# A change to a kernel

A Trainium2 kernel in raw Bass. Each change is traced through the code before it is run; then its result is given, and at the end why.

## The inputs

The reference program's inputs, by name, type and shape:

~~~text
x: float32 [8, 512, 256]
ctx_1024: float32 [8, 1601, 256]
L0_attn_past_kv: float32 [16, 16, 16]
L0_attn_W_qkv: float32 [256, 768]
L0_attn_gn_weight: float32 [16]
L0_attn_gn_bias: float32 [16]
L0_xattn_Wq: float32 [256, 256]
L0_xattn_bq: float32 [256]
L0_xattn_Wk: float32 [256, 256]
L0_xattn_bk: float32 [256]
L0_xattn_Wv: float32 [256, 256]
L0_xattn_bv: float32 [256]
L0_xattn_Wo: float32 [256, 256]
L0_xattn_bo: float32 [256]
L0_ffn_gate_w: float32 [8, 256]
L0_ffn_lb_bias: float32 [8]
L0_ffn_expert_gate_w: float32 [8, 128, 256]
L0_ffn_expert_up_w: float32 [8, 128, 256]
L0_ffn_expert_down_w: float32 [8, 256, 128]
L0_ffn_shared_gate_w: float32 [256, 256]
L0_ffn_shared_up_w: float32 [256, 256]
L0_ffn_shared_down_w: float32 [256, 256]
~~~

## The kernel

This version passes the check below. Parts that the changes do not touch are left out, as marked.

~~~python
from contextlib import ExitStack
import numpy as np
import concourse.bass as bass
from concourse import mybir
F32 = mybir.dt.float32
BF16 = mybir.dt.bfloat16
F32R = mybir.dt.float32r
ALU = mybir.AluOpType
ACT = mybir.ActivationFunctionType
AX = mybir.AxisListType
P = 128
B, T, D, H = 8, 512, 256, 16
HD = D // H
TT = T // P
KT = D // P
HT = P // HD
NT = B * TT
S = 1601
SC = -(-S // P)
# ... lines 20 to 29 left out
        def sb(name, shape, dt=F32):
            return ctx.enter_context(nc.sbuf_tensor(name, shape, dt))
        def sem(name):
            return ctx.enter_context(nc.semaphore(name))
        ps = ctx.enter_context(nc.psum_tensor("r_ps", [P, 8, 512], F32))
        ident = sb("r_ident", [P, P])
# ... lines 36 to 49 left out
        xnT = [sb(f"r_xnT{part}", [P, KT, T], F32R) for part in ("_rounded", "_rest")]
# ... lines 51 to 74 left out
        x_loaded, consts = sem("x_loaded"), sem("r_consts")
        filled, drained = sem("r_filled"), sem("r_drained")
# ... lines 77 to 85 left out
        NCONST = 10
# ... lines 87 to 272 left out
            def link(ins):
                steps[0] += 1
                ins.then_inc(link_r, 1)
                dve.wait_ge(link_r, base[0] + steps[0])
# ... lines 277 to 290 left out
            def normalise(b, n):
                dve.wait_ge(std_ready, n)
                link(nc.vector.reciprocal(rstd[:], std[:]))
                for t in range(TT):
                    ins = nc.vector.tensor_scalar(xn[:, t, :], x_all[:, bass.ds(b * TT + t, 1), :].rearrange("p o d -> p (o d)"),
                                                  lmv[:, t, 0:1], rstd[:, t:t + 1], ALU.subtract, ALU.mult)
                ins.then_inc(xn_ready, 1)
# ... lines 298 to 430 left out
G = 4
GH = H // G
KPARTS = [1, 0, 0]
QPARTS = [0, 1, 0]
NB = len(KPARTS)
XR = NB * HD
MR = 2
ROWS = 64
PAIRS = GH // 2
FULL = S // 512
TAIL_AT = FULL * 512 - 1
TAIL = S - TAIL_AT
W_BANKS = 3
# ... lines 444 to 452 stand in the diff
        out += [("tails", g, pair, half) for half in range(2)]
# ... lines 454 to 504 stand in the diff
    with ExitStack() as ctx:
        def sb(name, shape, dt=F32):
            return ctx.enter_context(nc.sbuf_tensor(name, shape, dt))
        def sem(name):
            return ctx.enter_context(nc.semaphore(name))
# ... lines 510 to 515 stand in the diff
        kst = [sb(f"x_kst{g}", [P, PAIRS, S], F32R) for g in range(G)]
        qst = [sb(f"x_qst{g}", [P, PAIRS, T], F32R) for g in range(G)]
        vst = [sb(f"x_vst{g}", [P, SC, GH, HD + 1]) for g in range(G)]
        v_all = sb("x_v_all", [P, SC, D])
# ... lines 520 to 522 left out
        rest = sb("x_rest", [P, 2, 512])
        zero = sb("x_zero", [P, 1])
        probs = sb("x_probs", [P, 4, 2, T])
        ou = sb("x_ou", [P, T])
        o_all = sb("x_o_all", [P, TT, D])
        oT = sb("x_oT", [P, KT, T])
        otmp = ou[:].rearrange("p (n d) -> p n d", n=2)
# ... lines 530 to 541 stand in the diff
        split_step, split_done = sem("split_step"), sem("split_done")
        q_spilled, k_spilled = sem("q_spilled"), [sem(f"k_spilled{f}") for f in range(KT)]
        v_ready = sem("v_ready")
# ... lines 545 to 560 stand in the diff
            split(engine, ops, lambda j: qp[:, f, j, :], b1, f, count, T)
        def split_k(engine, ops, b1, f, i, count):
            c, w = COLS[i]
            if f:
                engine.wait_ge(k_spilled[0], b1 * 16 + 16)
# ... lines 566 to 578 stand in the diff
            for t, name in ((ident, "ident"), (bq, "bq"), (bk, "bk"), (bv, "bv"), (bo, "bo")):
                sp.dma_start(t[:], io[name]).then_inc(consts, 16)
            for t, name in ((wq, "wq"), (wk, "wk"), (wv, "wv"), (wo, "wo")):
                sp.dma_start(t[:], io[name].rearrange("(k p) n -> p k n", p=P)).then_inc(consts, 16)
            def load_ctx(b):
                sp.dma_start(ctxT[:], io["ctxT"][b].rearrange("(k p) c -> p k c", p=P)).then_inc(ctx_loaded, 16)
            def spill_q(b):
                sp.wait_ge(split_done, b * SPLITS + KT)
                sp.dma_start(q_dram[b].rearrange("k j p t -> p (k j) t"),
                             qp[:].bitcast(F32).rearrange("p k j t -> p (k j) t")).then_inc(q_spilled, 16)
            def spill_k(b, f):
                sp.wait_ge(split_done, b * SPLITS + KT + (f + 1) * len(COLS))
                sp.dma_start(k_dram[b, f].rearrange("j p t -> p j t"), kp[:].bitcast(F32)).then_inc(k_spilled[f], 16)
            def load_group(b, g):
                f, lo = g // 2, (g % 2) * GH * HD
                if lo == 0:
                    sp.wait_ge(k_spilled[f], b * 16 + 16)
                    if f == 0:
                        sp.wait_ge(q_spilled, b * 16 + 16)
                for dst, src, parts in ((qst[g], q_dram, QPARTS), (kst[g], k_dram, KPARTS)):
                    for half in range(2):
                        for n, part in enumerate(parts):
                            at = half * ROWS + n * HD
                            rows = src[b, f, part, lo:lo + GH * HD, :].rearrange("(j h d) c -> h d j c", h=2, d=HD)
# ... lines 603 to 615 stand in the diff
            for f in range(KT):
# ... lines 617 to 647 stand in the diff
            batch(B - 1, "last")
        @block.tensor
# ... lines 650 to 656 stand in the diff
                    pe.wait_ge(xn_ready, b1 + 1)
# ... lines 658 to 664 stand in the diff
                elif kind == "k":
                    pe.wait_ge(ctx_loaded, b1 * 16 + 16)
                    c, w = COLS[item[2]]
# ... lines 668 to 670 left out
                elif kind == "v":
                    c0, n = V_RUNS[item[1]]
# ... lines 673 to 677 left out
                elif kind == "max":
                    _, g, pair, half, t, i = item
                    rows = slice(half * ROWS, half * ROWS + XR)
                    m = pe.matmul(o, qst[g][rows, pair, t * P:(t + 1) * P], kst[g][rows, pair, i * 512:(i + 1) * 512],
# ... lines 682 to 721 stand in the diff
                        if not (kind == "first" and g == 0):
                            pe.wait_ge(pv_evac, b * G + g)
                        pe.wait_ge(v_ready, b * 2 * G + 2 * (g + 1))
                    pe.wait_ge(exp_done, b * S_ITEMS + (g * 2 * SC + 2 * (q + 1)))
                    w = min(P, S - q * P)
                    for j in range(GH):
                        slot = (g * 2 * SC + 2 * q + j // 2) % 4
                        m = pe.matmul(ps[32 * j:32 * j + HD + 1, PV, :], vst[g][0:w, q, j, :],
                                      probs[0:w, slot, j % 2, :], start=q == 0, stop=q == SC - 1)
# ... lines 731 to 745 stand in the diff
                    for c in range(SC):
                        w = min(P, S - c * P)
                        for pair in range(2):
                            n = g * 2 * SC + 2 * c + pair
                            if not (kind == "first" and n < 2):
                                pe.wait_ge(exp_done, b * S_ITEMS + (n - 1))
                            for h in range(2):
                                rows = slice(h * ROWS, h * ROWS + XR + MR)
# ... lines 754 to 778 stand in the diff
                        for pair in range(2):
                            n = g * 2 * SC + 2 * c + pair
                            act.wait_ge(s_filled, b * S_ITEMS + (n + 1))
                            if not (kind == "first" and n // 2 < 2):
# ... lines 783 to 791 stand in the diff
            for g in range(G):
                nc.gpsimd.memset(kst[g][:].bitcast(F32), 1.0).then_inc(ones_set, 1)
            for g in range(G):
                nc.gpsimd.memset(vst[g][:], 1.0).then_inc(ones_set, 1)
            def splits(b1, at):
                for f in range(KT):
                    split_q(pool, nc.gpsimd, b1, f, at(("q", f)))
                for f in range(KT):
                    for i in range(len(COLS)):
                        split_k(pool, nc.gpsimd, b1, f, i, at(("k", f, i)))
            def place_v(g):
                for rows, lo, hi in ((P, 0, SC - 1), (S - (SC - 1) * P, SC - 1, SC)):
                    cols = slice(g * GH * HD, (g + 1) * GH * HD)
                    nc.gpsimd.tensor_tensor(
                        vst[g][0:rows, lo:hi, :, 0:HD],
                        v_all[0:rows, lo:hi, cols].rearrange("p c (j d) -> p c j d", d=HD),
# ... lines 808 to 826 stand in the diff
            batch(0, "first")
            with pool.Fori(1, B - 1) as b:
# ... lines 829 to 831 left out
        def _(dve):
            steps, base = [0], [0]
            def link(ins):
                steps[0] += 1
                ins.then_inc(link_x, 1)
                dve.wait_ge(link_x, base[0] + steps[0])
            def normalise(b):
                for t in range(TT):
                    row = bass.ds(b * TT + t, 1)
                    ins = nc.vector.tensor_scalar(
                        xn[:, t, :], x_all[:, row, :].rearrange("p o d -> p (o d)"),
# ... lines 843 to 879 stand in the diff
                elif kind == "tails":
                    _, g, pair, half = item
# ... lines 882 to 892 stand in the diff
                    link(nc.vector.reciprocal(rden[:], o4[:, :, :, HD]))
# ... lines 894 to 935 stand in the diff
            with dve.Fori(1, B - 1) as b:
                base[0] = (b - 1) * X_LINKS + before
                batch(b, "mid")
# ... lines 939 to 948 stand in the diff
HID = E + SH
NG = NT // TT
UNCHOSEN = -1e30
LEAD = 2
SHARED = SH * NG
def feed_forward(nc, x_all, io, out):
    with ExitStack() as ctx:
        def sb(name, shape, dt=F32):
            return ctx.enter_context(nc.sbuf_tensor(name, shape, dt))
        def sem(name):
            return ctx.enter_context(nc.semaphore(name))
        def parts(name, shape):
            return [sb(name + part, shape, F32R) for part in ("_rounded", "_rest")]
        ps = ctx.enter_context(nc.psum_tensor("f_ps", [P, 8, 512], F32))
        GATE, UP, DOWN, MISC = 0, 2, 4, 6
# ... lines 964 to 970 stand in the diff
        raw = sb("f_raw", [P, KT, E * P])
        raw_d = raw[:].rearrange("p k n -> p (k n)").rearrange("p (j d) -> p j d", j=E)
# ... lines 973 to 981 left out
        xnT = parts("f_xnT", [P, KT, NT * P])
# ... lines 983 to 986 left out
        chosen = sb("f_chosen", [P, NT, E])
        total = sb("f_total", [P, NT])
# ... lines 989 to 995 stand in the diff
        consts, stored, link_f = sem("f_consts"), sem("f_stored"), sem("f_link")
        var_ready, std_ready, xn_ready = sem("f_var"), sem("f_std_ready"), sem("f_xn_ready")
        turned, xs_drained, xnT_rounded, xnT_split = sem("turned"), sem("xs_drained"), sem("xnT_rounded"), sem("xnT_split")
        logits_filled, logits_drained = sem("logits_filled"), sem("logits_drained")
        logits_ready, score_ready, sums_ready, off_ready = (sem("logits_ready"), sem("score_ready"),
                                                            sem("sums_ready"), sem("off_ready"))
        sums_filled, off_filled, off_turned = sem("sums_filled"), sem("off_filled"), sem("off_turned")
        ws_loaded, w_loaded, w_rounded, w_split = sem("ws_loaded"), sem("w_loaded"), sem("w_rounded"), sem("w_split")
        wd_scaled = sem("wd_scaled")
        gate_filled, up_filled, silu_done, hid_done = (sem("gate_filled"), sem("up_filled"), sem("silu_done"),
                                                       sem("hid_done"))
        hid_rounded, hid_split, hid_used = sem("hid_rounded"), sem("hid_split"), sem("hid_used")
        down_filled, down_drained = sem("down_filled"), sem("down_drained")
        NCONST = 6
# ... lines 1010 to 1226 left out
        def _(dve):
            steps = [0]
            def link(ins):
                steps[0] += 1
                ins.then_inc(link_f, 1)
                dve.wait_ge(link_f, steps[0])
            def normalise(n):
                for t in range(TT):
                    row = bass.ds(n * TT + t, 1)
                    ins = nc.vector.tensor_scalar(
                        xn[:, t, :], x_all[:, row, :].rearrange("p o d -> p (o d)"),
                        mv[:, row, 0:1].rearrange("p o d -> p (o d)"), rstd[:, row], ALU.subtract, ALU.mult)
                ins.then_inc(xn_ready, 1)
# ... lines 1240 to 1257 left out
            def add_down(n, group, last_number):
                for half in range(2):
# ... lines 1260 to 1264 left out
                    nc.vector.tensor_tensor(xb, xb, ps[:, DOWN + half, :].rearrange("p (t d) -> p t d", t=2),
                                            ALU.add).then_inc(down_drained, 1)
            def moments(n, tiles):
                for t in range(tiles.start, tiles.stop):
                    ins = nc.vector.bn_stats(bst[:, t, :], x_all[:, t, :])
                link(ins)
                for t in range(tiles.start, tiles.stop):
                    ins = nc.vector.bn_aggr(mv[:, t, :], bst[:, t, :])
                link(ins)
# ... lines 1274 to 1279 stand in the diff
            keep_xs(0, True)
            moments(2, ROOTS[1])
            normalise(1)
# ... lines 1283 to 1316 left out
            nc.vector.tensor_scalar(off[:], chosen[:], -UNCHOSEN, UNCHOSEN, ALU.mult, ALU.add).then_inc(off_ready, 1)
# ... lines 1318 to 1321 left out
            link(nc.vector.tensor_tensor(cmp[:], cmp[:], total[:].unsqueeze(2).broadcast_to([P, NT, E]), ALU.mult))
            nc.vector.tensor_reduce(out=sums[:, 0:E], in_=cmp[:].rearrange("p n e -> p e n"), axis=AX.X, op=ALU.add)
            nc.vector.tensor_reduce(out=sums[:, E:2 * E], in_=chosen[:].rearrange("p n e -> p e n"), axis=AX.X,
# ... lines 1325 to 1331 stand in the diff
            link(nc.vector.tensor_scalar(wmean[:, E:2 * E], ps[:, MISC + 1, E:2 * E], 1.0, None, ALU.max))
            link(nc.vector.reciprocal(wmean[:, E:2 * E], wmean[:, E:2 * E]))
            link(nc.vector.tensor_tensor(wmean[:, 0:E], ps[:, MISC + 1, 0:E], wmean[:, E:2 * E], ALU.mult))
            dve.wait_ge(w_loaded, 16 * 3)
            for j in range(E):
                ins = nc.vector.tensor_scalar(raw_d[:, j, :], raw_d[:, j, :], wmean[:, j:j + 1], None, ALU.mult)
            ins.then_inc(wd_scaled, 1)
# ... lines 1339 to 1347 left out
def build(nc, io, out, stage=3):
    with ExitStack() as ctx:
        x_all = ctx.enter_context(nc.sbuf_tensor("x_all", [P, NT, D], F32))
# ... lines 1351 to 1362 left out
def shape_constants(bf16):
# ... lines 1364 to 1372 left out
    return {
# ... lines 1374 to 1376 left out
        "kscale": kscale.astype(f),
        "headmask": (head[:, None] == np.arange(HT)[None, :]).astype(f),
        "blockmask": (head[:, None] == head[None, :]).astype(f),
# ... lines 1380 to 1386 stand in the diff
def kernel(**inputs):
    import ml_dtypes
    import concourse.bacc as bacc
    from concourse.bass_utils import run_bass_kernel_spmd as run
    a = {k: np.asarray(v) for k, v in inputs.items()}
    def rows(v):
# ... lines 1393 to 1426 left out
~~~

## The check

Each version is built for the chip and then run in the instruction-level simulator with its race detector on. The run must end, and the outputs must be finite and agree with the reference within bounds. A version can fail by a data race, a semaphore race, a deadlock, NaN or inf, wrong values, a read of memory that it has not written, or a refusal by the build. The simulator fills memory that was never written with NaN and refuses most reads of bytes that still belong to an earlier tile.

## Change 1, to the kernel above

~~~diff
--- before.py
+++ after.py
@@ -444,9 +444,12 @@
 COLS = [(i * 512, w) for i, w in enumerate(widths(S, 512))]
 V_RUNS = [(0, 2), (2, 2), (4, 2), (6, 2), (8, 2), (10, 1), (11, 1), (12, 1)]
 SPLITS = KT + KT * len(COLS)
-K_CHUNKS = (1, 3, 6, 8)
-V_CHUNKS = ((1, 11), (1, 12), (2, 11), (2, 12), (3, 1), (3, 4), (3, 7), (3, 11))
-def next_group_items(g):
+AHEAD = 4
+SHIFT_CHUNK = SC - 3
+K_CHUNKS = (2, 4, 6, 8)
+V_CHUNKS = ((1, 9), (1, 11), (2, 9), (2, 11), (3, 2), (3, 4), (3, 6), (3, 8))
+BY_ACT = ("xnT", "q", "k", "v", "shift", "oT")
+def maxima_items(g):
     out = []
     for pair in range(PAIRS):
         out += [("max", g, pair, half, t, i) for t in range(TT) for i in range(FULL) for half in range(2)]
@@ -454,51 +457,62 @@
     return out
 def projection_items():
     q = [("xnT", f) for f in range(KT)] + [("q", f) for f in range(KT)]
-    k = [("k", f, i) for f in range(KT) for i in range(len(COLS))]
+    k = [[("k", f, i) for i in range(len(COLS))] for f in range(KT)]
     v = [("v", i) for i in range(len(V_RUNS))]
     return q, k, v
 def work_of(prev, following):
-    plan = [[[] for _ in range(SC)] for _ in range(G)]
+    front = [[[] for _ in range(SC)] for _ in range(G)]
+    mid = [[[] for _ in range(SC)] for _ in range(G)]
     q, k, v = projection_items()
     if prev:
-        plan[0][1].append(("norm", G - 1))
-        plan[0][3] += [("oT", 0), ("oT", 1)]
-        plan[0][5].append(("wo", 0))
-        plan[0][6].append(("wo", 1))
+        mid[0][1].append(("norm", G - 1))
+        mid[0][3] += [("oT", 0), ("oT", 1)]
+        mid[0][5].append(("wo", 0))
+        mid[0][6].append(("wo", 1))
     if following:
-        plan[0][7] += q[0:2]
-        late_q = [(0, 11), (0, 12)]
-        for n, item in enumerate(k):
-            plan[1 + n // len(COLS)][K_CHUNKS[n % len(COLS)]].append(item)
-        for item, (g, c) in zip(q[2:4] + v, late_q + list(V_CHUNKS)):
-            if c != SC - 2:
-                plan[g][c].append(item)
+        mid[0][7] += q[0:2]
+        mid[0][9].append(q[2])
+        mid[0][11].append(q[3])
+        for f in range(KT):
+            for c, item in zip(K_CHUNKS, k[f]):
+                mid[1 + f][c].append(item)
+        for (g, c), item in zip(V_CHUNKS, v):
+            mid[g][c].append(item)
     for g in range(1, G):
-        plan[g][1].append(("norm", g - 1))
+        mid[g][1].append(("norm", g - 1))
     for g in range(G):
         if g < G - 1 or following:
-            todo = next_group_items((g + 1) % G)
-            for c in range(SC - 2):
-                m = 5 if c < 8 else 4
-                plan[g][c] += todo[:m]
-                todo = todo[m:]
+            mid[g][SHIFT_CHUNK].append(("shift", (g + 1) % G))
+    early = 2 * 2 * AHEAD
+    for g in range(G):
+        if g < G - 1 or following:
+            todo = maxima_items((g + 1) % G)
+            if prev or g:
+                todo = todo[early:]
+            for c in range(SC - AHEAD):
+                n = 2 * -(-len(todo) // (2 * (SC - AHEAD - c)))
+                front[g][c] += todo[0:2]
+                mid[g][c] += todo[2:n]
+                todo = todo[n:]
             assert not todo
-            plan[g][SC - 2].append(("shift", (g + 1) % G))
-    if following:
-        for item, (g, c) in zip(q[2:4] + v, late_q + list(V_CHUNKS)):
-            if c == SC - 2:
-                plan[g][c].append(item)
-    return plan
+        if g < G - 2 or following:
+            todo = maxima_items((g + 2) % G)[:early]
+            for c in range(SC - AHEAD, SC):
+                front[g][c] += todo[0:2]
+                mid[g][c] += todo[2:4]
+                todo = todo[4:]
+    return [[(front[g][c], mid[g][c]) for c in range(SC)] for g in range(G)]
 def order(plan):
-    return [item for group in plan for chunk in group for item in chunk]
+    return [item for group in plan for chunk in group for part in chunk for item in part]
 def prologue_items():
     q, k, v = projection_items()
-    return q + k + v + next_group_items(0) + [("shift", 0)]
-N_PRO = len(prologue_items())
-N_FIRST = len(order(work_of(False, True)))
-N_MID = len(order(work_of(True, True)))
-PREV = N_MID - N_FIRST
-X_LINKS = 10
+    return q + k[0] + v + k[1] + maxima_items(0) + [("shift", 0)]
+def drains(items, by_act):
+    return sum((item[0] in BY_ACT) == by_act for item in items)
+PLANS = {"first": work_of(False, True), "mid": work_of(True, True), "last": work_of(True, False)}
+PROLOGUE = prologue_items()
+N_PRO, N_FIRST, N_MID = len(PROLOGUE), len(order(PLANS["first"])), len(order(PLANS["mid"]))
+X_LINKS = 14
 S_ITEMS = 2 * SC * G
 def cross_attention(nc, x_all, ln2, io):
     assert N_MID % W_BANKS == 0
@@ -510,6 +524,7 @@
         ps = ctx.enter_context(nc.psum_tensor("x_ps", [P, 8, 512], F32))
         PV, WORK = 4, 5
         ident = sb("x_ident", [P, P])
+        identr = sb("x_identr", [P, P], F32R)
         wq, wk, wv, wo = (sb("x_w" + n, [P, KT, D]) for n in "qkvo")
         bq, bk = sb("x_bq", [P, KT]), sb("x_bk", [P, KT])
         bv, bo = sb("x_bv", [P, D]), sb("x_bo", [P, D])
@@ -530,12 +545,13 @@
         xn, xnT = o_all, oT
         mx = sb("x_mx", [P, GH, TT, FULL + 1])
         negm = sb("x_negm", [P, TT, GH])
-        mrows = [sb(f"x_mrows{part}", [GH, T], F32R) for part in range(MR)]
+        mparts = sb("x_mparts", [P, TT, GH, MR], F32R)
+        mrows = sb("x_mrows", [GH * MR, T], F32R)
         rden = sb("x_rden", [P, TT, GH])
         k_dram = nc.dram_tensor("k_parts", [B, KT, 2, P, S], F32, kind="Internal").ap()
         q_dram = nc.dram_tensor("q_parts", [B, KT, 2, P, T], F32, kind="Internal").ap()
         consts, ctx_loaded, ones_set = sem("x_consts"), sem("ctx_loaded"), sem("ones_set")
-        filled, drained = sem("w_filled"), sem("w_drained")
+        filled, drained_v, drained_a = sem("w_filled"), sem("w_drained_v"), sem("w_drained_a")
         s_filled, exp_done, pv_used = sem("s_filled"), sem("exp_done"), sem("pv_used")
         pv_evac = sem("pv_evac")
         xn_ready, negm_ready, m_loaded = sem("x_xn_ready"), sem("negm_ready"), sem("m_loaded")
@@ -545,16 +561,29 @@
         kq_loaded = [sem(f"kq_loaded{g}") for g in range(G)]
         link_x = sem("x_link")
         NCONST = 9
-        NSET = 2 * G + 2
-        MLOADS = 16 * GH * MR
+        NSET = 2 * G + 3
+        MLOADS = 16 * GH
         KQ = 16 * 2 * NB * 2
-        plans = {"first": work_of(False, True), "mid": work_of(True, True), "last": work_of(True, False)}
-        def start_of(b):
-            return N_PRO if isinstance(b, int) and b == 0 else b * N_MID + N_PRO - PREV
+        def at_start(b, counted):
+            pro, first, mid = (counted(items) for items in (PROLOGUE, order(PLANS["first"]), order(PLANS["mid"])))
+            return pro if isinstance(b, int) and b == 0 else b * mid + (pro + first - mid)
+        def drained(b, by_act):
+            return at_start(b, lambda items: drains(items, by_act))
+        def after(b, kind, item):
+            items = order(PLANS[kind])
+            by_act = item[0] in BY_ACT
+            return drained(b, by_act) + drains(items[:items.index(item) + 1], by_act)
+        def after0(item):
+            return drains(PROLOGUE[:PROLOGUE.index(item) + 1], item[0] in BY_ACT)
         def bank_of(b, n):
-            return WORK + ((N_PRO if isinstance(b, int) and b == 0 else N_PRO - PREV) + n) % W_BANKS
-        def position(kind, item):
-            return order(plans[kind]).index(item)
+            return WORK + ((N_PRO if isinstance(b, int) and b == 0 else N_PRO + N_FIRST) + n) % W_BANKS
+        def split(engine, ops, dst, b1, n, count, w):
+            engine.wait_ge(drained_a, count)
+            whole = rest[:, n % 2, 0:w]
+            ops.tensor_tensor(dst(0), whole, zero[:].broadcast_to([P, w]), ALU.add).then_inc(split_step, 1)
+            engine.wait_ge(split_step, b1 * SPLITS + (n + 1))
+            ops.tensor_tensor(dst(1), whole, dst(0), ALU.subtract).then_inc(split_done, 1)
+            engine.wait_ge(split_done, b1 * SPLITS + (n + 1))
         def split_q(engine, ops, b1, f, count):
             if not (isinstance(b1, int) and b1 == 0):
                 engine.wait_ge(q_spilled, b1 * 16)
@@ -566,13 +595,6 @@
             elif not (isinstance(b1, int) and b1 == 0):
                 engine.wait_ge(k_spilled[1], b1 * 16)
             split(engine, ops, lambda j: kp[:, j, c:c + w], b1, KT + f * len(COLS) + i, count, w)
-        def split(engine, ops, dst, b1, n, count, w):
-            engine.wait_ge(drained, count)
-            whole = rest[:, n % 2, 0:w]
-            ops.tensor_tensor(dst(0), whole, zero[:].broadcast_to([P, w]), ALU.add).then_inc(split_step, 1)
-            engine.wait_ge(split_step, b1 * SPLITS + (n + 1))
-            ops.tensor_tensor(dst(1), whole, dst(0), ALU.subtract).then_inc(split_done, 1)
-            engine.wait_ge(split_done, b1 * SPLITS + (n + 1))
         block = ctx.enter_context(nc.Block())
         @block.sync
         def _(sp):
@@ -603,13 +625,12 @@
                             sp.dma_start(dst[at:at + HD, :, :].bitcast(F32), rows[half]).then_inc(kq_loaded[g], 16)
             def attended(b, g):
                 sp.wait_ge(s_filled, b * S_ITEMS + (g + 1) * 2 * SC)
-            def load_shift(b, g, done):
-                sp.wait_ge(drained, done)
+            def load_shift(g, done):
+                sp.wait_ge(drained_a, done)
                 for j in range(GH):
-                    for part in range(MR):
-                        at = (j % 2) * ROWS + XR + part
-                        sp.dma_start(qst[g][at:at + 1, j // 2, :].bitcast(F32),
-                                     mrows[part][j:j + 1, :].bitcast(F32)).then_inc(m_loaded, 16)
+                    at = (j % 2) * ROWS + XR
+                    sp.dma_start(qst[g][at:at + MR, j // 2, :].bitcast(F32),
+                                 mrows[j * MR:(j + 1) * MR, :].bitcast(F32)).then_inc(m_loaded, 16)
             load_ctx(0)
             sp.wait_ge(ones_set, NSET)
             spill_q(0)
@@ -617,31 +638,27 @@
                 spill_k(0, f)
                 load_group(0, 2 * f)
                 load_group(0, 2 * f + 1)
-            load_shift(0, 0, N_PRO)
+            load_shift(0, drains(PROLOGUE, True))
             def batch(b, kind):
-                start = start_of(b)
                 if kind != "last":
-                    if kind == "first":
-                        sp.wait_ge(drained, N_PRO)
-                    else:
-                        sp.wait_ge(drained, start)
+                    sp.wait_ge(drained_a, drained(b, True))
                     load_ctx(b + 1)
                 if kind != "first":
                     attended(b - 1, G - 1)
                     load_group(b, G - 1)
                 for g in range(G):
+                    if kind != "last" and g > 1:
+                        attended(b, g - 1)
+                        load_group(b + 1, g - 1)
+                    if g < G - 1 or kind != "last":
+                        load_shift((g + 1) % G, after(b, kind, ("shift", (g + 1) % G)))
                     if kind != "last":
                         if g == 1:
                             spill_q(b + 1)
                             spill_k(b + 1, 0)
-                        if g >= 1:
-                            if g > 1:
-                                attended(b, g - 1)
-                            load_group(b + 1, g - 1)
+                            load_group(b + 1, 0)
                         if g == 2:
                             spill_k(b + 1, 1)
-                    if g < G - 1 or kind != "last":
-                        load_shift(b, (g + 1) % G, start + (position(kind, ("shift", (g + 1) % G)) + 1))
             batch(0, "first")
             with sp.Fori(1, B - 1) as b:
                 batch(b, "mid")
@@ -650,7 +667,11 @@
         def _(pe):
             pe.wait_ge(consts, 16 * NCONST)
             pe.wait_ge(ones_set, NSET)
-            def work(item, bank, b, b1, at):
+            def tail(o, g, pair, half, t):
+                rows = slice(half * ROWS, half * ROWS + XR)
+                return pe.matmul(o[:, t * TAIL:(t + 1) * TAIL], qst[g][rows, pair, t * P:(t + 1) * P],
+                                 kst[g][rows, pair, TAIL_AT:S], start=True, stop=True)
+            def work(item, bank, b1, ready):
                 o = ps[:, bank, :]
                 kind = item[0]
                 if kind == "xnT":
@@ -658,7 +679,7 @@
                     for t in range(TT):
                         m = pe.transpose(o[:, t * P:(t + 1) * P], xn[:, t, item[1] * P:(item[1] + 1) * P], ident[:])
                 elif kind == "q":
-                    pe.wait_ge(drained, at(("xnT", 1)))
+                    pe.wait_ge(drained_a, ready(("xnT", 1)))
                     for kk in range(KT):
                         m = pe.matmul(o, wq[:, kk, item[1] * P:(item[1] + 1) * P], xnT[:, kk, :],
                                       start=kk == 0, stop=kk == KT - 1)
@@ -682,40 +703,48 @@
                                   start=True, stop=True)
                 elif kind == "tails":
                     _, g, pair, half = item
-                    rows = slice(half * ROWS, half * ROWS + XR)
+                    if half == 0:
+                        return
+                    before = ps[:, WORK + (bank - WORK - 1) % W_BANKS, :]
                     for t in range(TT):
-                        m = pe.matmul(o[:, t * TAIL:(t + 1) * TAIL], qst[g][rows, pair, t * P:(t + 1) * P],
-                                      kst[g][rows, pair, TAIL_AT:S], start=True, stop=True)
+                        m0 = tail(before, g, pair, 0, t)
+                        m = tail(o, g, pair, 1, t)
+                    m0.then_inc(filled, 1)
                 elif kind == "shift":
                     for t in range(TT):
-                        m = pe.matmul(o[0:GH, t * P:(t + 1) * P], negm[:, t, :], ident[:], start=True, stop=True)
+                        m = pe.matmul(o[0:GH * MR, t * P:(t + 1) * P], mparts[:, t, :, :], identr[:],
+                                      start=True, stop=True)
                 elif kind == "norm":
                     for t in range(TT):
                         m = pe.transpose(o[:, t * P:(t + 1) * P], ou[:, t * P:(t + 1) * P], ident[:])
                 elif kind == "oT":
-                    pe.wait_ge(drained, at(("norm", G - 1)))
+                    pe.wait_ge(drained_v, ready(("norm", G - 1)))
                     for t in range(TT):
                         m = pe.transpose(o[:, t * P:(t + 1) * P], o_all[:, t, item[1] * P:(item[1] + 1) * P],
                                          ident[:])
                 elif kind == "wo":
-                    pe.wait_ge(drained, at(("oT", 1)))
+                    pe.wait_ge(drained_a, ready(("oT", 1)))
                     for n in range(2):
                         t = 2 * item[1] + n
                         for kk in range(KT):
                             m = pe.matmul(o[:, n * D:(n + 1) * D], oT[:, kk, t * P:(t + 1) * P], wo[:, kk, :],
                                           start=kk == 0, stop=kk == KT - 1)
                 m.then_inc(filled, 1)
-            for n, item in enumerate(prologue_items()):
+            def wait_bank(before, n, v, a):
+                by_act = before[n][0] in BY_ACT
+                pe.wait_ge(drained_a if by_act else drained_v, (a if by_act else v) + drains(before[:n + 1], by_act))
+            for n, item in enumerate(PROLOGUE):
                 if n >= W_BANKS:
-                    pe.wait_ge(drained, n - W_BANKS + 1)
+                    wait_bank(PROLOGUE, n - W_BANKS, 0, 0)
                 if item == ("max", 0, 0, 0, 0, 0):
                     pe.wait_ge(kq_loaded[0], KQ)
                 if item == ("shift", 0):
                     pe.wait_ge(negm_ready, 1)
-                work(item, WORK + n % W_BANKS, 0, 0, lambda i: prologue_items().index(i) + 1)
+                work(item, WORK + n % W_BANKS, 0, after0)
             def batch(b, kind):
-                start = start_of(b)
-                plan = plans[kind]
+                previous = {"first": PROLOGUE, "mid": order(PLANS["mid"]), "last": order(PLANS["mid"])}[kind][-W_BANKS:]
+                before = previous + order(PLANS[kind])
+                base_v, base_a = (drained(b, a) - drains(previous, a) for a in (False, True))
                 k = [0]
                 def values(g, q):
                     if q == 0:
@@ -731,15 +760,14 @@
                     m.then_inc(pv_used, 1)
                 def fill(g, items):
                     for item in items:
-                        nxt = (g + 1) % G
-                        if item == ("max", nxt, 0, 0, 0, 0):
-                            pe.wait_ge(kq_loaded[nxt], (b + (g == G - 1)) * KQ + KQ)
+                        if item[0] == "max" and item[2:] == (0, 0, 0, 0):
+                            pe.wait_ge(kq_loaded[item[1]], (b + (item[1] <= g)) * KQ + KQ)
                         if item[0] == "shift":
                             pe.wait_ge(negm_ready, b * G + (g + 2))
                         if item[0] == "norm":
                             pe.wait_ge(pv_evac, b * G + g)
-                        pe.wait_ge(drained, start + (k[0] - W_BANKS + 1))
-                        work(item, bank_of(b, k[0]), b, b + 1, lambda i: start + (position(kind, i) + 1))
+                        wait_bank(before, k[0], base_v, base_a)
+                        work(item, bank_of(b, k[0]), b + 1, lambda i: after(b, kind, i))
                         k[0] += 1
                 for g in range(G):
                     pe.wait_ge(m_loaded, b * MLOADS * G + MLOADS * (g + 1))
@@ -754,25 +782,70 @@
                                 m = pe.matmul(ps[0:w, 2 * (n % 2) + h, :], kst[g][rows, pair, c * P:c * P + w],
                                               qst[g][rows, pair, :], start=True, stop=True)
                             m.then_inc(s_filled, 1)
-                            if c != SC - 2:
-                                fill(g, plan[g][c][0:2] if pair == 0 else plan[g][c][2:3])
+                            fill(g, PLANS[kind][g][c][pair])
                         if c:
                             values(g, c - 1)
-                        fill(g, plan[g][c] if c == SC - 2 else plan[g][c][3:])
                     values(g, SC - 1)
             batch(0, "first")
             with pe.Fori(1, B - 1) as b:
                 batch(b, "mid")
             batch(B - 1, "last")
-            n = start_of(B - 1) + len(order(plans["last"]))
-            end = [("norm", G - 1), ("oT", 0), ("oT", 1), ("wo", 0), ("wo", 1)]
+            last = order(PLANS["last"])
+            end = last + [("norm", G - 1), ("oT", 0), ("oT", 1), ("wo", 0), ("wo", 1)]
+            base_v, base_a = (drained(B - 1, a) for a in (False, True))
+            def ready(item):
+                by_act = item[0] in BY_ACT
+                return (base_a if by_act else base_v) + drains(end[:end.index(item, len(last)) + 1], by_act)
             pe.wait_ge(pv_evac, B * G)
-            for i, item in enumerate(end):
-                pe.wait_ge(drained, n + i - W_BANKS + 1)
-                work(item, WORK + (n + i) % W_BANKS, B - 1, B, lambda it: n + end.index(it) + 1)
+            for n in range(len(last), len(end)):
+                wait_bank(end, n - W_BANKS, base_v, base_a)
+                work(end[n], bank_of(B - 1, n), B, ready)
         @block.scalar
         def _(act):
+            def work(item, bank, b, b1, kind, count, shifts):
+                o = ps[:, bank, :]
+                later = not (isinstance(b1, int) and b1 == 0)
+                if item[0] == "q":
+                    keep_whole(o, bq[:, item[1]:item[1] + 1], item[1], b1, T, count)
+                elif item[0] == "k":
+                    _, f, i = item
+                    keep_whole(o, bk[:, f:f + 1], KT + f * len(COLS) + i, b1, COLS[i][1], count)
+                elif item[0] == "v":
+                    c0, n = V_RUNS[item[1]]
+                    w = min(P, S - c0 * P)
+                    if c0 == 0 and later:
+                        act.wait_ge(v_ready, b1 * 2 * G)
+                    act.wait_ge(filled, count)
+                    nc.scalar.activation(v_all[0:w, c0:c0 + n, :], o[0:w, 0:n * D].rearrange("p (c d) -> p c d", c=n),
+                                         ACT.Copy).then_inc(drained_a, 1)
+                elif item[0] == "xnT":
+                    if kind == "mid":
+                        act.wait_ge(drained_v, after(b, kind, ("wo", 1)))
+                    act.wait_ge(filled, count)
+                    nc.scalar.activation(xnT[:, item[1], :], o, ACT.Copy).then_inc(drained_a, 1)
+                elif item[0] == "oT":
+                    act.wait_ge(filled, count)
+                    nc.scalar.activation(oT[:, item[1], :], o, ACT.Copy).then_inc(drained_a, 1)
+                elif item[0] == "shift":
+                    if not (isinstance(shifts, int) and shifts == 0):
+                        act.wait_ge(m_loaded, shifts * MLOADS)
+                    act.wait_ge(filled, count)
+                    nc.scalar.activation(mrows[:], o[0:GH * MR, :], ACT.Copy).then_inc(drained_a, 1)
+            def keep_whole(o, bias, n, b1, w, count):
+                if not (isinstance(b1, int) and b1 == 0 and n < 2):
+                    act.wait_ge(split_done, b1 * SPLITS + (n - 1))
+                act.wait_ge(filled, count)
+                nc.scalar.activation(rest[:, n % 2, 0:w], o[:, 0:w], ACT.Identity, bias=bias).then_inc(drained_a, 1)
+            def evacuate(groups):
+                act.wait_ge(pv_used, groups)
+                nc.scalar.activation(ou[:], ps[:, PV, :], ACT.Copy).then_inc(pv_evac, 1)
+            act.wait_ge(consts, 16 * NCONST)
+            for n, item in enumerate(PROLOGUE):
+                if item[0] in BY_ACT:
+                    work(item, WORK + n % W_BANKS, 0, 0, "prologue", n + 1, 0)
             def batch(b, kind):
+                start = at_start(b, len)
+                k = 0
                 for g in range(G):
                     for c in range(SC):
                         w = min(P, S - c * P)
@@ -783,9 +856,30 @@
                                 act.wait_ge(pv_used, b * (S_ITEMS // 2) + (n // 2 - 1))
                             nc.scalar.activation(probs[0:w, n % 4, :, :], ps[0:w, 2 * (n % 2):2 * (n % 2) + 2, :],
                                                  ACT.Exp, scale=HD ** -0.5).then_inc(exp_done, 1)
+                            if c == 0 and pair == 0 and not (kind == "first" and g == 0):
+                                if g == 0:
+                                    tail = order(PLANS["mid"])
+                                    tail = tail[tail.index(("norm", G - 2)) + 1:]
+                                    act.wait_ge(drained_v, drained(b, False) - drains(tail, False))
+                                elif g > 1:
+                                    act.wait_ge(drained_v, after(b, kind, ("norm", g - 2)))
+                                elif kind != "first":
+                                    act.wait_ge(drained_v, after(b, kind, ("wo", 1)))
+                                evacuate(b * (S_ITEMS // 2) + g * SC)
+                            for item in PLANS[kind][g][c][pair]:
+                                if item[0] in BY_ACT:
+                                    work(item, bank_of(b, k), b, b + 1, kind, start + (k + 1), b * G + (g + 1))
+                                k += 1
             batch(0, "first")
-            with act.Fori(1, B) as b:
+            with act.Fori(1, B - 1) as b:
                 batch(b, "mid")
+            batch(B - 1, "last")
+            act.wait_ge(drained_v, after(B - 1, "last", ("norm", G - 2)))
+            evacuate(B * (S_ITEMS // 2))
+            n = len(order(PLANS["last"]))
+            for i, item in enumerate([("norm", G - 1), ("oT", 0), ("oT", 1)]):
+                if item[0] in BY_ACT:
+                    work(item, bank_of(B - 1, n + i), B - 1, B, "end", at_start(B - 1, len) + n + i + 1, 0)
         @block.gpsimd
         def _(pool):
             nc.gpsimd.memset(zero[:], 0.0).then_inc(ones_set, 1)
@@ -808,19 +902,17 @@
                         bv[0:rows, cols].rearrange("p (j d) -> p j d", d=HD).unsqueeze(1).broadcast_to(
                             [rows, hi - lo, GH, HD]), ALU.add).then_inc(v_ready, 1)
             pool.wait_ge(ones_set, NSET)
-            at0 = lambda i: prologue_items().index(i) + 1
-            pool.wait_ge(drained, at0(("v", len(V_RUNS) - 1)))
+            pool.wait_ge(consts, 16 * NCONST)
+            pool.wait_ge(drained_a, after0(("v", len(V_RUNS) - 1)))
             for g in range(G):
                 place_v(g)
             def batch(b, kind):
-                start = start_of(b)
-                at = lambda i: start + (position(kind, i) + 1)
                 if kind != "first":
                     pool.wait_ge(pv_used, b * (S_ITEMS // 2))
                     place_v(G - 1)
                 if kind != "last":
-                    splits(b + 1, at)
-                    pool.wait_ge(drained, at(("v", len(V_RUNS) - 1)))
+                    splits(b + 1, lambda item: after(b, kind, item))
+                    pool.wait_ge(drained_a, after(b, kind, ("v", len(V_RUNS) - 1)))
                     for g in range(G - 1):
                         pool.wait_ge(pv_used, b * (S_ITEMS // 2) + SC * (g + 1))
                         place_v(g)
@@ -843,37 +935,20 @@
                         ln2[:, row, 0:1].rearrange("p o d -> p (o d)"), ln2[:, row, 1:2].rearrange("p o d -> p (o d)"),
                         ALU.subtract, ALU.mult)
                 ins.then_inc(xn_ready, 1)
-            def keep_whole(o, bias, n, b1, w):
-                if not (isinstance(b1, int) and b1 == 0 and n < 2):
-                    dve.wait_ge(split_done, b1 * SPLITS + (n - 1))
-                return nc.vector.tensor_scalar(rest[:, n % 2, 0:w], o[:, 0:w], bias, None, ALU.add)
-            def shift_of(count):
-                dve.wait_ge(drained, count)
-                nc.vector.tensor_reduce(out=negm[:].rearrange("p t j -> p j t"), in_=mx[:], axis=AX.X, op=ALU.max,
-                                        negate=True).then_inc(negm_ready, 1)
-            def work(item, bank, b, b1, count, shifts):
+            def shift_of(count, shifts):
+                dve.wait_ge(drained_v, count)
+                if not (isinstance(shifts, int) and shifts == 0):
+                    dve.wait_ge(m_loaded, shifts * MLOADS)
+                link(nc.vector.tensor_reduce(out=negm[:].rearrange("p t j -> p j t"), in_=mx[:], axis=AX.X, op=ALU.max,
+                                             negate=True))
+                link(nc.vector.tensor_copy(mparts[:, :, :, 0], negm[:]))
+                nc.vector.tensor_tensor(mparts[:, :, :, 1], negm[:], mparts[:, :, :, 0],
+                                        ALU.subtract).then_inc(negm_ready, 1)
+            def work(item, bank, b1, filled_at, count, shifts):
                 o = ps[:, bank, :]
                 kind = item[0]
-                if kind == "shift":
-                    shift_of(count - 1)
-                dve.wait_ge(filled, count)
-                if kind == "xnT":
-                    ins = nc.vector.tensor_copy(xnT[:, item[1], :], o)
-                elif kind == "q":
-                    f = item[1]
-                    ins = keep_whole(o, bq[:, f:f + 1], f, b1, T)
-                elif kind == "k":
-                    _, f, i = item
-                    c, w = COLS[i]
-                    ins = keep_whole(o, bk[:, f:f + 1], KT + f * len(COLS) + i, b1, w)
-                elif kind == "v":
-                    c0, n = V_RUNS[item[1]]
-                    w = min(P, S - c0 * P)
-                    if c0 == 0 and not (isinstance(b1, int) and b1 == 0):
-                        dve.wait_ge(v_ready, b1 * 2 * G)
-                    ins = nc.vector.tensor_copy(v_all[0:w, c0:c0 + n, :],
-                                                o[0:w, 0:n * D].rearrange("p (c d) -> p c d", c=n))
-                elif kind == "max":
+                dve.wait_ge(filled, filled_at)
+                if kind == "max":
                     _, g, pair, half, t, i = item
                     j = 2 * pair + half
                     ins = nc.vector.tensor_reduce(out=mx[:, j, t, i:i + 1], in_=o, axis=AX.X, op=ALU.max)
@@ -882,11 +957,6 @@
                     j = 2 * pair + half
                     ins = nc.vector.tensor_reduce(out=mx[:, j, :, FULL], in_=o[:, 0:TT * TAIL].rearrange("p (t c) -> p t c", t=TT),
                                                   axis=AX.X, op=ALU.max)
-                elif kind == "shift":
-                    if not (isinstance(shifts, int) and shifts == 0):
-                        dve.wait_ge(m_loaded, shifts * MLOADS)
-                    link(nc.vector.tensor_copy(mrows[0][:], o[0:GH, :]))
-                    ins = nc.vector.tensor_tensor(mrows[1][:], o[0:GH, :], mrows[0][:], ALU.subtract)
                 elif kind == "norm":
                     g = item[1]
                     o4 = o.rearrange("p (t j e) -> p t j e", t=TT, j=GH)
@@ -894,42 +964,48 @@
                     ins = nc.vector.tensor_tensor(
                         o_all[:, :, g * GH * HD:(g + 1) * GH * HD].rearrange("p t (j d) -> p t j d", d=HD),
                         o4[:, :, :, 0:HD], rden[:].unsqueeze(3).broadcast_to([P, TT, GH, HD]), ALU.mult)
-                elif kind == "oT":
-                    ins = nc.vector.tensor_copy(oT[:, item[1], :], o)
                 elif kind == "wo":
                     link(nc.vector.tensor_tensor(otmp, o.rearrange("p (n d) -> p n d", n=2),
                                                  bo[:].unsqueeze(1).broadcast_to([P, 2, D]), ALU.add))
                     xb = x_all[:, bass.ds((b1 - 2) * TT + 2 * item[1], 2), :]
                     ins = nc.vector.tensor_tensor(xb, xb, otmp, ALU.add)
-                ins.then_inc(drained, 1)
+                ins.then_inc(drained_v, 1)
                 if kind == "wo":
-                    dve.wait_ge(drained, count)
-                if kind == "q" and isinstance(b1, int) and b1 == 0:
-                    split_q(dve, nc.vector, 0, f, count)
-                if kind == "k" and isinstance(b1, int) and b1 == 0:
-                    split_k(dve, nc.vector, 0, f, i, count)
+                    dve.wait_ge(drained_v, count)
+                if kind == "tails" and item[2:] == (PAIRS - 1, 1):
+                    shift_of(count, shifts)
             dve.wait_ge(consts, 16 * NCONST)
             nc.vector.memset(ps[:, PV, :], 0.0).then_inc(ones_set, 1)
+            nc.vector.tensor_copy(identr[:], ident[:]).then_inc(ones_set, 1)
+            normalise(0)
             dve.wait_ge(ones_set, NSET)
-            normalise(0)
-            for n, item in enumerate(prologue_items()):
-                work(item, WORK + n % W_BANKS, 0, 0, n + 1, 0)
-            def evacuate(groups):
-                dve.wait_ge(pv_used, groups)
-                return nc.vector.tensor_copy(ou[:], ps[:, PV, :]).then_inc(pv_evac, 1)
+            for n, item in enumerate(PROLOGUE):
+                if item[0] == "q":
+                    split_q(dve, nc.vector, 0, item[1], after0(item))
+                elif item[0] == "k":
+                    split_k(dve, nc.vector, 0, item[1], item[2], after0(item))
+                elif item[0] not in BY_ACT:
+                    work(item, WORK + n % W_BANKS, 0, n + 1, after0(item), 0)
             def batch(b, kind):
-                start = start_of(b)
-                plan = plans[kind]
+                start = at_start(b, len)
+                items = order(PLANS[kind])
                 k = 0
                 for g in range(G):
-                    if not (kind == "first" and g == 0):
-                        evacuate(b * (S_ITEMS // 2) + g * SC)
                     for c in range(SC):
                         if g == 0 and c == 5 and kind != "last":
+                            if kind == "mid":
+                                dve.wait_ge(drained_a, after(b, kind, ("oT", 1)))
+                            else:
+                                dve.wait_ge(drained_a, after0(("xnT", 1)))
                             normalise(b + 1)
-                        for item in plan[g][c]:
-                            work(item, bank_of(b, k), b, b + 1, start + (k + 1), b * G + (g + 1))
-                            k += 1
+                        for part in PLANS[kind][g][c]:
+                            for item in part:
+                                if item == ("norm", 0) and kind != "last":
+                                    dve.wait_ge(drained_a, after(b, kind, ("xnT", 1)))
+                                if item[0] not in BY_ACT:
+                                    count = drained(b, False) + drains(items[:k + 1], False)
+                                    work(item, bank_of(b, k), b + 1, start + (k + 1), count, b * G + (g + 1))
+                                k += 1
             batch(0, "first")
             before = steps[0]
             steps[0] = 0
@@ -939,10 +1015,12 @@
             assert steps[0] == X_LINKS, steps[0]
             base[0], steps[0] = before + (B - 2) * X_LINKS, 0
             batch(B - 1, "last")
-            evacuate(B * (S_ITEMS // 2))
-            n = start_of(B - 1) + len(order(plans["last"]))
+            n = len(order(PLANS["last"]))
+            v = at_start(B - 1, lambda items: drains(items, False)) + drains(order(PLANS["last"]), False)
             for i, item in enumerate([("norm", G - 1), ("oT", 0), ("oT", 1), ("wo", 0), ("wo", 1)]):
-                work(item, WORK + (n + i) % W_BANKS, B - 1, B + 1, n + i + 1, 0)
+                if item[0] not in BY_ACT:
+                    v += 1
+                    work(item, bank_of(B - 1, n + i), B + 1, at_start(B - 1, len) + n + i + 1, v, 0)
 E = 8
 TOPK = 2
 SH = 2
@@ -964,7 +1042,7 @@
         ident = sb("f_ident", [P, P])
         identb = sb("f_identb", [P, P], BF16)
         ones = sb("f_ones", [P, P])
-        pickb = sb("f_pickb", [E, E * P], BF16)
+        pickb = sb("f_pickb", [P, E * P], BF16)
         gate_w = sb("f_gate_w", [P, KT, E])
         lb = sb("f_lb", [P, E])
         raw_s = sb("f_raw_s", [P, 3, KT, SH * P])
@@ -989,7 +1067,7 @@
         sums = sb("f_sums", [P, 2 * E])
         wmean = sb("f_wmean", [P, 2 * E])
         off = sb("f_off", [P, NT, E], BF16)
-        offT = sb("f_offT", [E, T], BF16)
+        offT = sb("f_offT", [P, T], BF16)
         act_g = sb("f_act_g", [P, 2, T])
         hid_whole = sb("f_hid_whole", [P, 2, T])
         hid = parts("f_hid", [P, 2, T])
@@ -1274,6 +1352,7 @@
                 nc.vector.tensor_scalar(mv[:, tiles, 1], mv[:, tiles, 1], EPS, None, ALU.add).then_inc(var_ready, 1)
                 dve.wait_ge(std_ready, n)
                 link(nc.vector.reciprocal(rstd[:, tiles], std[:, tiles]))
+            link(nc.vector.memset(offT[:], 0.0))
             moments(1, ROOTS[0])
             normalise(0)
             dve.wait_ge(consts, 16 * NCONST)
@@ -1325,7 +1404,7 @@
                                     op=ALU.add).then_inc(sums_ready, 1)
             def keep_off(n):
                 dve.wait_ge(off_filled, n + 1)
-                nc.vector.tensor_copy(offT[:], ps[0:E, MISC, :]).then_inc(off_turned, 1)
+                nc.vector.tensor_copy(offT[0:E, :], ps[0:E, MISC, :]).then_inc(off_turned, 1)
             keep_off(0)
             add_down(NG - 1, NG - 1, SHARED - 1)
             dve.wait_ge(sums_filled, 1)
@@ -1380,7 +1459,7 @@
         "chunkdecay": (gamma[hs] ** f(P)).astype(f),
         "ones": np.ones((P, P), f),
         "identb": np.eye(P, dtype=bf16),
-        "pickb": (np.arange(E)[:, None] == np.arange(E * P)[None, :] // P).astype(bf16),
+        "pickb": (np.arange(P)[:, None] == np.arange(E * P)[None, :] // P).astype(bf16),
         "meanw": np.full((P, P), 1.0 / P, f),
     }
 STAGE = 3
~~~

### Trace

1. Hunks in order.
- Plan builders: `maxima_items`, `front`/`mid` parts, `AHEAD = 4`, `BY_ACT`, new prologue order, `X_LINKS = 14`.
- Buffers and semaphores: `identr`, `mparts`, one `mrows` of 8 rows; `drained` becomes `drained_v`/`drained_a`; `NSET` and `MLOADS` change; new count helpers.
- `split` moves and waits `drained_a`.
- SP: `load_shift` sends two rows per DMA and comes before the spills.
- PE: paired tails, an F32R shift matmul, `wait_bank`, tail base counts.
- ACT: drains xnT, q, k, v, shift and oT; takes over `evacuate`; peels its last batch.
- Pool: waits on `consts` and `drained_a`.
- DVE: `shift_of` makes `mparts`; new cross-engine waits.
- Feed-forward: `pickb` and `offT` become 128 rows, with an `offT` memset.

2. Plan sizes. `maxima_items` gives 2×(24+2) = 52 items, and `early` is 16. A steady group has 36 left over 9 chunks: n = 4, two front and two mid. First batch, group 0 has 52: eight chunks of 6, then 4. N_MID = 4 norm + 2 oT + 2 wo + 4 + 8 + 8 + 4 shift + 208 = 240, divisible by 3, so `assert N_MID % W_BANKS == 0` holds. N_FIRST = 27 + 224 = 251 and N_PRO = 73. Batches after the first start at bank phase N_PRO + N_FIRST, as `bank_of` says. The last batch takes early items for groups 2 and 3 at g = 0 and 1 and nothing at g = 3, so every group is covered once.

3. Can the two tails halves be separated? They sit at even indices (24,25 and 50,51; 8,9 and 34,35 after the early cut), and every slice is even, so both share a part and are adjacent. Half 0 passes `wait_bank` and returns; half 1 passes its own wait and writes `before` = the preceding bank. Half 1's wait concerns an item two before half 0, so nothing waits on the unissued half. `m0` and `m` each raise `filled`, in issue order; the Trainium skill states that matmuls complete in program order. The two row tiles write different banks, which is what its rule on row tiles demands.

4. Bank counts. `before` is three earlier items plus the plan, so `before[k]` is item k−3; the base subtracts those three's drains. In the loop they come from mid, though trip b = 1 follows first: both end in early max items, all DVE, so the counts agree. In the end section `n - W_BANKS` indexes `end` directly against `drained(B - 1, ...)`. Consistent.

5. `mx` is single. Early maxima of group g+2 start in chunk 9; the last tails of g+1 fall in chunk 8, where DVE runs `shift_of`, whose reduce is linked before any later max write. `mparts` is rewritten only after `m_loaded >= shifts * MLOADS`. Batch b, group g uses b·4+g+1, the number of earlier shifts; those loads follow ACT's drain and hence the PE read. `mrows` has the same wait on ACT. Columns j·2+part match rows `mrows[j * MR:(j + 1) * MR]`. MLOADS is 4 DMAs × 16. The operands are F32R on both sides, written by DVE copies; `identr` is covered by NSET = 1 + 4 + 4 + 2 = 11.

6. Shared `ou`. ACT's evacuation at g > 1 waits for norm g−2; at g = 1 for `("wo", 1)`, because `otmp` aliases `ou`; at g = 0 for the previous batch's norm 2 by subtracting drains after it. Group 3 of first and mid are identical in that range, so b = 1 is right. `pv_evac` totals 3 + 24 + 4 + 1 = 32 = B·G, the final PE wait. Values q = 0 waits for the evacuation, so PV has no PE/ACT overlap.

7. `o_all`/`xn` and `oT`/`xnT`. `normalise(b + 1)` waits for oT 1 (or the prologue xnT 1); norm 0 waits for xnT 1. The last batch omits that wait: its o_all readers are the oT transposes, and DVE has already met `filled` for wo, which PE issued after oT drained. ACT's xnT write waits for wo 1 in mid; ACT's oT write follows ACT's own drain of q, whose `filled` implies PE finished reading xnT. Ordered.

8. `rest` and splits. ACT writes buffer n%2 after split n−2 finished; for n = 0, count b1·10−1 covers split 8, also buffer 0. Does Pool's first split increment `split_done` unordered with DVE's prologue splits? It waits for `drained_a` of q in batch 0, behind PE items that needed DVE's maxima drains, which follow those splits. Ordered.

9. Deadlock: SP now blocks at g = 1 on shift 2 (chunk 10) before `spill_q`, `spill_k(…, 0)`. Up to there PE needs only k[0] at chunks 2–8; their splits need the previous batch's spills. At g = 2, k[1] item 2 needs `k_spilled[0]`, issued by then. Early group 0 at g = 2 chunk 9 needs `load_group(b + 1, 0)`, sent at g = 1; early group 1 at g = 3 needs the load sent at g = 2 before `load_shift(3)`. The count `(b + (item[1] <= g)) * KQ + KQ` gives b+1 exactly for these.

10. Is kst[0] overwritten at g = 1 without `attended(b, 0)`? SP first met shift 2 and the splits' counts, both behind PE work after group 0's scores. For g > 1 `attended` is explicit.

11. ACT against PE: ACT drains part n after exp n, and PE fills part n after score n, so PE never waits on an ACT drain behind an unissued score. Exp at chunk c needs values c−2, issued in chunk c−1. v item 0 waits `v_ready` b1·8, met in every batch but the first by `place_v(G - 1)` at Pool's batch start.

12. X_LINKS: 4×2 shift + 4 norm + 2 wo = 14. DVE `work` calls match the new six parameters, and wo's rows (b1−2) give b−1 in batches and B−1 at the end. ACT waits `consts` before using biases; the Trainium skill lists copy and identity as filler in every table set. SBUF use falls: one 2 KiB `mrows` goes, 640 bytes come.

13. Feed-forward. The memset of `offT` is linked before anything; `keep_off` overwrites rows 0–7. `pickb` rows 8–127 equal no index below 8, so they are zero, and rows 8–127 add zero. The matmul using them and the DRAM declaration of `pickb` are left out; both operands grew together.

14. Weighing: no fault was found. The riskiest new access is ACT overwriting `ou` while `otmp` and norm use it, closed by `act.wait_ge(drained_v, after(b, kind, ("wo", 1)))` and the norm waits. Residual risk lies in the three-dimensional `mparts[:, t, :, :]` stationary operand and in unseen lines. The forecast is a pass.

Verdict before the run: it passes the check (chance of passing: 81 in 100).

### Result

The version passed the check. It also gave the right result on a Trainium2 chip.

## Why change 1 passed

A near version failed with a semaphore race:

~~~text
SemaphoreRace: SP (I-1705) waits for semaphore $124 ones_set >= 10, which can be met by Pool (I-8108) (incremented it to 1), Pool (I-8109) (incremented it to 2), Pool (I-8110) (incremented it to 3), Pool (I-8111) (incremented it to 4), Pool (I-8112) (incremented it to 5), Pool (I-8113) (incremented it to 6), Pool (I-8114) (incremented it to 7), Pool (I-8115) (incremented it to 8), Pool (I-8116) (incremented it to 9), DVE (I-8344) (incremented it to 10) and also by Pool (I-8108) (incremented it to 1), Pool (I-8109) (incremented it to 2), Pool (I-8110) (incremented it to 3), Pool (I-8111) (incremented it to 4), Pool (I-8112) (incremented it to 5), Pool (I-8113) (incremented it to 6), Pool (I-8 [cut]
~~~

From that version to this one:

~~~diff
--- before.py
+++ after.py
@@ -562,5 +562,5 @@
         link_x = sem("x_link")
         NCONST = 9
-        NSET = 2 * G + 2
+        NSET = 2 * G + 3
         MLOADS = 16 * GH
         KQ = 16 * 2 * NB * 2
~~~

The near version broke the startup barrier. `ones_set` gets 1 from `zero`, 4 from `kst`, 4 from `vst`, 1 from the `ps[:, PV, :]` memset and 1 from the new `identr` copy: 9 from Pool, 2 from DVE, 11 in all. `NSET = 2 * G + 3` is 11, so each wait on it needs every increment.

The near version differs only in `NSET = 2 * G + 2`, which is 10. Its message names SP's `ones_set >= 10`, met by nine Pool increments and DVE (I-8344), and also by another set. That set is cut off; likely it is eight Pool increments and both DVE ones. Pool and DVE are not ordered with each other there, so 10 does not say which write is missing. The rule comes from the message: different increments must not be able to meet one wait. Before the change there were ten increments, so 10 was then the full count.

From the code, the last `vst` memset or the `identr` copy could be the one outstanding; later waits (`v_ready`, `negm_ready`) seem to order their uses, so harm on a chip from 10 is unclear and not run. The version with 11 passed in the simulator and gave the right result on a chip.

The trace in hindsight. The forecast was right. Step 5 decided it: "NSET = 1 + 4 + 4 + 2 = 11" counts every increment, though it never asks whether a smaller count would be ambiguous. Step 14 put the greatest risk elsewhere, on `ou`.

Step 5 is false in "written by DVE copies": `identr` and `mparts[:, :, :, 0]` come from `tensor_copy`, but `mparts[:, :, :, 1]` from `tensor_tensor` with `ALU.subtract`.

The other counts recheck: 240, 251 and 73 items, 14 links, 32 evacuations, 640 bytes. Step 13 rested on a left-out matmul and DRAM declaration. The passes settle the doubts about the stationary `mparts[:, t, :, :]` and those unseen lines for this version.

To carry over. When a change adds an increment to a startup semaphore raised by two unordered engines, recount all increments and check that each wait asks for the full total, unless each increment left out is ordered after the wait or after the increments it counts; with neither order, one less lets different subsets meet it.
